# A change to a kernel

A Trainium2 kernel in raw Bass. Each change is traced through the code before it is run; then its result is given, and at the end why.

## The inputs

From the reference program:

~~~python
kernel_name = 'mk_flamingo_gated_d1_seqx_r2_d42bd2'
~~~

The reference program's inputs, by name, type and shape:

~~~text
x: float32 [8, 224, 512]
ctx_1024: float32 [8, 750, 512]
g_xattn: float32 [1]
g_ffn: float32 [1]
L0_xattn_Wq: float32 [512, 512]
L0_xattn_Wkv: float32 [512, 1024]
L0_xattn_Wout: float32 [512, 512]
L0_xattn_gm: float32 [512]
L0_xattn_bm: float32 [512]
L0_xattn_gl: float32 [512]
L0_xattn_bl: float32 [512]
L0_ffn_W_fc: float32 [2048, 512]
L0_ffn_W_proj: float32 [512, 2048]
~~~

## The kernel

This version passes the check below. Parts that the changes do not touch are left out, as marked.

~~~python
from contextlib import ExitStack
import concourse.bass as bass
from concourse import mybir
F32 = mybir.dt.float32
F32R = mybir.dt.float32r
BF16 = mybir.dt.bfloat16
ALU = mybir.AluOpType
ACT = mybir.ActivationFunctionType
AX = mybir.AxisListType
P = 128
EPS = 1e-5
LOWEST = -3.0e38
# ... lines 13 to 15 left out
def flamingo_block(nc, x, ctx_in, g_xattn, g_ffn, Wq, Wkv, Wout, gm, bm, gl, bl, WfcT, WprojT, out):
    B, L, D = x.shape
    T = ctx_in.shape[1]
    F = WfcT.shape[1]
    DH = 64
    HEADS = D // DH
    DC = D // P
    LT = L // 2
    CTX_TILES = 6
    CT = T // CTX_TILES
    TILES = CTX_TILES + 2
    KEYS = T + L
    HALF = (KEYS // 2 + 1) // 2 * 2
    XO = 2
    PAIRS = HEADS // 2
# ... lines 31 to 35 left out
    ROWS = [CT] * CTX_TILES + [LT] * 2
# ... lines 37 to 40 left out
    VF = 6
    VL = TILES - VF
    GROUP_AT = [0, 4 * CT, KEYS]
    PASSES = ((0, 0), (0, 1), (1, 0))
    TG = 512
# ... lines 46 to 61 left out
    with keep:
        def sb(stack, name, shape, dt=F32):
            return stack.enter_context(nc.sbuf_tensor(name, shape, dt))
        def sem(name):
            return keep.enter_context(nc.semaphore(name))
        ident = sb(keep, "ident", [P, P])
        ident_b = sb(keep, "ident_b", [P, P], BF16)
        ones = sb(keep, "ones", [P, DH])
        gate_in = sb(keep, "gate_in", [P, 2])
        gate = sb(keep, "gate", [P, 2])
# ... lines 72 to 85 left out
        score = keep.enter_context(nc.psum_tensor("score", [P, 4, 512], F32))
        work = [keep.enter_context(nc.psum_tensor(f"work{i}", [P, 512], F32)) for i in range(2)]
        maxes = keep.enter_context(nc.psum_tensor("maxes", [P, 512], F32))
        heads_out = keep.enter_context(nc.psum_tensor("heads_out", [P, 512], F32))
# ... lines 90 to 102 left out
        vals = sb(a, "vals", [P, TILES, D])
# ... lines 104 to 106 left out
        on32 = sb(a, "on32", [P, L])
        oT = sb(a, "oT", [P, 2, PAIRS, L], F32R)
        wo = sb(a, "wo", [P, 2, DC, D], F32R)
        xres = sb(a, "xres", [P, 2, D])
# ... lines 111 to 161 left out
        def kq_bank(c, u, first):
            return work[kq_index(c, u, first) % 2]
        def value_bank(t):
# ... lines 165 to 174 stand in the diff
        vec_in = sem("vec_in")
        vec_mm = sem("vec_mm")
# ... lines 177 to 213 left out
        kq_done = sem("kq_done")
        v_mm = sem("v_mm")
        v_done = sem("v_done")
# ... lines 217 to 234 left out
        rden_done = sem("rden_done")
        on_done = sem("on_done")
        ohi_done = sem("ohi_done")
        o_done = sem("o_done")
        wo_mm = sem("wo_mm")
        x1_done = [sem(f"x1_done{i}") for i in range(2)]
# ... lines 241 to 285 left out
        NA = B
# ... lines 287 to 395 left out
        def _(pe):
            def product(bank, lhs, rhs, chunks, passes=PASSES):
                n = 0
                for i, j in passes:
                    for k in range(chunks):
                        mm = pe.matmul(bank, lhs(i, k), rhs(j, k), start=(n == 0),
                                       stop=(n == len(passes) * chunks - 1))
                        n += 1
                return mm
            def transposes(b, g, first=False):
                pe.wait_ge(ln_done, (b - 1) * TILES + 4 * (g + 1))
                for k in range(DC):
                    if g == 1:
                        pe.wait_ge(xlo_done, b * 2 * DC + (k + 1))
                    elif not first:
                        pe.wait_ge(top_done, b * PAIRS * FOLDS - FOLDS - (2 if k < 2 else 0))
                    for t in range(4 * g, 4 * g + 4):
                        at = AT[t] - GROUP_AT[g]
# ... lines 414 to 420 stand in the diff
                        pe.wait_ge(xlo_done, b * 2 * DC + (4, 8)[u])
                    n = kq_index(c, u, first)
                    if n == 8:
                        pe.wait_ge(v_done, b * VF + 5)
                    elif n == 9:
                        pe.wait_ge(v_lat, b * VL + 1)
                    elif n == 10:
# ... lines 428 to 433 stand in the diff
                    ends = XO if with_shift(c, u, first) else 0
                    lo, hi = ((XO - ends, XO + HALF), (XO + HALF, XO + KEYS), (XO + T, XO + KEYS + ends))[u]
                    product(bank[:, 0:hi - lo], lambda i, k: (wk if u < 2 else wq)[:, i, k, cols],
                            lambda i, k: xT[:, i, k, lo:hi], DC).then_inc(kq_mm, 1)
# ... lines 438 to 447 stand in the diff
                else:
                    pe.wait_ge(kq_done, b * 12 + 9)
                product(value_bank(t)[0:ROWS[t], :], lambda i, k: xT[:, i, k, XO + AT[t]:XO + AT[t] + ROWS[t]],
                        lambda i, k: wv[:, i, k, :], DC).then_inc(v_mm, 1)
            def scores(b, p, half, first=False, last=False):
                s = p % 2
                pe.wait_ge(kq_done, b * 12 + (3 * p + 3))
                n = b * PAIRS + p
                for k in (2 * half, 2 * half + 1):
# ... lines 457 to 466 left out
                    for t in (2 * k, 2 * k + 1):
                        for n_, (i, j) in enumerate(PASSES):
                            for e in range(2):
                                rows = slice(e * DH, (e + 1) * DH)
                                mm = pe.matmul(score[0:ROWS[t], 2 * (k % 2) + e, t % 2 * L:(t % 2 + 1) * L],
                                               kst[rows, s, i, AT[t]:AT[t] + ROWS[t]], qst[rows, s, j, :],
                                               start=(n_ == 0), stop=(n_ == 2))
                    mm.then_inc(s_mm, 1)
            def max_transposes(b, p):
                pe.wait_ge(rmax_done, b * PAIRS + (p + 1))
                pe.transpose(maxes[0:QB, 0:P], rmax[:, :], ident[:, :]).then_inc(mxT_mm, 1)
# ... lines 478 to 512 stand in the diff
                bank = z_bank(g, i)
                for k in range(DC):
                    mm = pe.transpose(bank[:, k * P:(k + 1) * P], zt[:, i, k * P:(k + 1) * P], ident[:, :])
                mm.then_inc(zt_mm, 1)
            def up(g, j, lo=0, hi=len(PASSES)):
                n = TOK[g]
# ... lines 519 to 525 stand in the diff
                    pe.wait_ge(relu_done, g * FC + (j - 1))
                pe.wait_ge(*lo_ready(PIECES.index(("up", j))))
                for m in range(lo, hi):
                    w, a_ = PASSES[m]
                    for k in range(DC):
                        mm = pe.matmul(up_bank(j)[:, 0:n], wf[:, w, j, k * P:(k + 1) * P], zT[:, a_, k, 0:n],
                                       start=(m == 0 and k == 0), stop=(m == len(PASSES) - 1 and k == DC - 1))
                if hi == len(PASSES):
                    mm.then_inc(up_mm, 1)
            def down(g, j, ds=range(DC)):
                n = TOK[g]
                pe.wait_ge(h_lo, g * FC + (j + 1))
                if j == 0 and ds[0] == 0:
                    pe.wait_ge(y_done, g * DC)
                pe.wait_ge(*lo_ready(PIECES.index(("down", j))))
                for d in ds:
                    for m, (w, a_) in enumerate(PASSES):
                        mm = pe.matmul(score[:, d, 0:n], wp[:, w, j, d * P:(d + 1) * P], h_part(g, j, a_)[:, 0:n],
                                       start=(j == 0 and m == 0), stop=(j == FC - 1 and m == 2))
                    if j == FC - 1:
# ... lines 546 to 598 stand in the diff
                max_rows(b, 1)
                keys_queries(b, 2, (2,))
# ... lines 601 to 636 stand in the diff
                product(heads_out[:, :], lambda i, k: offsets[:, i, k, at:at + P], lambda i, k: w[:, i, k, :], DC,
                        passes=((0, 0), (1, 0), (0, 1))).then_inc(ready, 1)
            def row_columns(ready, done):
                pe.wait_ge(ready, 1)
                for c in range(DC):
                    mm = pe.transpose(heads_out[:, c * P:(c + 1) * P], vrow[:, c * P:(c + 1) * P], ident[:, :])
                mm.then_inc(done, 1)
            def first_transposes(*ts):
                for t in ts:
# ... lines 646 to 651 left out
                    for k in range(DC):
                        if g == 1 and t == 4:
                            pe.wait_ge(xlo_done, k + 1)
                        mm = pe.transpose(score[:, k, at:at + ROWS[t]], xin[0:ROWS[t], t, k * P:(k + 1) * P],
# ... lines 656 to 661 left out
            def first_keys():
# ... lines 663 to 672 left out
                for k in range(DC):
                    pe.wait_ge(xlo_done, k + 1)
                    mm = pe.matmul(bank, wk[:, 0, k, 0:P], xT[:, 1, k, 0:XO + HALF], start=False, stop=(k == DC - 1))
# ... lines 676 to 691 left out
            pe.wait_ge(kq_done, 4)
# ... lines 693 to 695 left out
            scores(0, 0, 1)
            keys_queries(0, 2, (1,), first=True)
# ... lines 698 to 700 left out
            values(0, 0)
            row_columns(v_row, v_shift_mm)
            values(0, 1)
            pe.wait_ge(v_shift, 1)
            max_transposes(0, 0)
# ... lines 706 to 715 stand in the diff
                for i in range(NT[g]):
                    if i < 2:
                        pe.wait_ge(relu_done, g * FC - 1 + i)
                    elif g > 1:
                        pe.wait_ge(fin_done, T0[min(g - 1, SMALL - 1)])
                    group_transpose(g, i)
            def last_down(at, n, bank, back, after):
# ... lines 723 to 725 left out
                for j in range(FC):
                    for m, (w, a_) in enumerate(PASSES):
                        mm = pe.matmul(score[:, bank, 0:n], wp[:, w, j, d * P:(d + 1) * P],
                                       h_part(FINAL, j, a_)[:, at:at + n],
                                       start=(j == 0 and m == 0), stop=(j == FC - 1 and m == 2))
                    if j == FC - 1:
                        mm.then_inc(y_mm, 1)
                    if j == after:
                        unit_back(back)
            def spikes_back(g, *tiles):
# ... lines 736 to 739 left out
                for i in tiles:
# ... lines 741 to 743 left out
                    for k in range(DC):
                        mm = pe.transpose(bank[:, k * P:(k + 1) * P], spikes[:, k * n + i * P:k * n + (i + 1) * P],
                                          ident_b[:, :])
                    mm.then_inc(spkT_mm, 1)
            def unit_back(u):
# ... lines 749 to 751 left out
                last = spikes[:, d * TG + at:d * TG + at + n]
# ... lines 753 to 755 left out
                for i in range(n // P):
                    tile = slice(i * P, (i + 1) * P)
                    if u == 0:
                        mm = pe.transpose(bank[:, tile], last[:, tile], ident_b[:, :])
                    else:
                        for k in range(5):
                            mm = pe.matmul(bank[:, tile], step_spikes(u)[:, k, tile] if k < 4 else last[:, tile],
# ... lines 763 to 842 left out
        def _(act):
            def copy_scores(b, p, *steps, first=False):
                if not first and steps[0] == 0:
                    act.wait_ge(pv_mm, b * PAIRS + (p - 1))
                    act.wait_ge(dsum_done, b * PAIRS + (p - 1))
                for k in steps:
                    act.wait_ge(s_mm, (b * PAIRS + p) * STEPS_S + (k + 1))
                    r = ROWS[2 * k]
                    for e in range(2):
                        act.activation(probs[0:r, (2 * p + e) % 4, 2 * k * L:(2 * k + 2) * L],
                                       score[0:r, 2 * (k % 2) + e, 0:2 * L], ACT.Copy).then_inc(s_copied, 1)
            def exponentials(b, h):
                act.wait_ge(sub_done, b * HEADS + (h + 1))
                act.activation(probs[0:CT, h % 4, 0:CTX_TILES * L], probs[0:CT, h % 4, 0:CTX_TILES * L], ACT.Exp)
                act.activation(probs[0:LT, h % 4, CTX_TILES * L:], probs[0:LT, h % 4, CTX_TILES * L:],
                               ACT.Exp).then_inc(exp_done, 1)
# ... lines 859 to 883 left out
            def variances(b, g):
                act.wait_ge(mv_done, b * TILES + 4 * (g + 1))
                act.activation(nmu[:, 4 * g:4 * g + 4], mv[:, 4 * g:4 * g + 4, 0], ACT.Copy, scale=-1.0)
                if g == 0:
                    act.activation(ve[:, 0:4], mv[:, 0:4, 1], ACT.Identity, bias=eps[:, 0:1]).then_inc(ve_done, 1)
                else:
                    act.activation(ve[:, 4:6], mv[:, 4:6, 1], ACT.Identity, bias=eps[:, 0:1])
                    act.activation(ve[:, 6:8], mv[:, 6:8, 1], ACT.Identity, bias=eps[:, 1:2],
                                   scale=1.0 + EPS).then_inc(ve_done, 1)
            def layer_norm(b, g):
                act.wait_ge(rstd_done, (b - 1) * 2 + (g + 1))
                for t in range(4 * g, 4 * g + 4):
                    r = ROWS[t]
                    act.activation(xin[0:r, t, :], xin[0:r, t, :], ACT.Identity, bias=nmr[0:r, t:t + 1],
                                   scale=rstd[0:r, t:t + 1]).then_inc(ln_done, 1)
            def copy_values(b, *ts):
                act.wait_ge(pv_mm, b * PAIRS)
                for t in ts:
                    act.wait_ge(v_mm, b * TILES + (t + 1))
                    act.activation(vals[0:ROWS[t], t, :], value_bank(t)[0:ROWS[t], :], ACT.Copy).then_inc(v_done, 1)
# ... lines 904 to 917 left out
            def heads_hi(b, p):
                act.wait_ge(on_done, b * PAIRS + (p + 1))
                act.wait_ge(wo_mm, b * 2)
                act.activation(oT[:, 0, p, :], on32[:, :], ACT.Identity,
                               bias=shift[:, 2, p, 0:1]).then_inc(ohi_done, 1)
            def group_hi(g, *tiles):
                for i in tiles:
                    act.wait_ge(zt_mm, T0[g] + (i + 1))
                    act.activation(zT[:, 0, :, i * P:(i + 1) * P],
                                   z_bank(g, i).rearrange("p (k r) -> p k r", k=DC),
                                   ACT.Copy).then_inc(z_hi, 1)
            def split_weights(*pieces):
                for n in pieces:
                    act.wait_ge(fw_in[n % SLOTS], 16 * (n // SLOTS + 1))
                    act.activation(piece(n, 0), stage(n), ACT.Copy).then_inc(fw_hi, 1)
# ... lines 933 to 941 left out
            def relus(g, *js):
                n = TOK[g]
                for j in js:
                    act.wait_ge(up_mm, g * FC + (j + 1))
                    if j < 2:
                        act.wait_ge(h_hi, g * FC)
                    else:
                        act.wait_ge(h_hi, g * FC + (j - 1))
                    act.activation(relu[:, j % 2, 0:n], up_bank(j)[:, 0:n], ACT.Relu).then_inc(relu_done, 1)
            def squares(g, j):
# ... lines 952 to 957 left out
                elif g < FINAL:
# ... lines 959 to 986 stand in the diff
                squares(0, 0)
                exponentials(b, 6)
                relus(0, 2)
                split_weights(5)
                exponentials(b, 7)
                squares(0, 1)
                relus(0, 3)
                act.wait_ge(last_sum, 4)
                act.wait_ge(pv_done, NA * PAIRS - 1)
                split_weights(6)
                squares(0, 2)
                heads_hi(b, 2)
                relus(0, 4)
                heads_hi(b, 3)
                act.wait_ge(pv_done, NA * PAIRS)
                split_weights(7, 8, 9)
                squares(0, 3)
                relus(0, 5)
                split_weights(10, 11)
                squares(0, 4)
# ... lines 1007 to 1055 stand in the diff
                        act.wait_ge(wk_in[k // 2], 16)
                    else:
# ... lines 1058 to 1060 left out
            def take_row(ready, done):
                act.wait_ge(ready, 1)
                act.activation(vrow[:, :], heads_out[:, :], ACT.Copy).then_inc(done, 1)
# ... lines 1064 to 1068 left out
            act.dma_start(xin[EVEN:CT, 0:4, :], first_tiles(0, 4)[EVEN:CT]).then_inc(ends_in[0], 16)
# ... lines 1070 to 1110 left out
            act.activation(gate[:, :], gate_in[:, :], ACT.Tanh).then_inc(gate_half, 1)
            act.wait_ge(w_lo[2], DC)
            act.wait_ge(w_lo[3], DC)
            copy_values(0, 0)
            act.wait_ge(v_shift_mm, 1)
            act.activation(shift[:, 2, :, 0:1], heads_out[:, :].rearrange("p (c r) -> p c r", c=DC)[:, :, LT:LT + 1],
                           ACT.Copy).then_inc(v_shift, 1)
            copy_values(0, 1)
# ... lines 1119 to 1125 stand in the diff
            last_batch(NA - 1)
            def take_y(g):
# ... lines 1128 to 1131 left out
                for d in range(DC):
                    act.wait_ge(y_mm, g * DC + (d + 1))
                    act.activation(y_at(g)[:, d * n:(d + 1) * n], score[:, d, 0:n], ACT.Copy).then_inc(y_done, 1)
# ... lines 1135 to 1175 left out
        def _(dve):
            def folds(b, p, *steps):
                n = (b * PAIRS + p) * FOLDS
                for k in steps:
                    dve.wait_ge(s_copied, (b * PAIRS + p) * COPIES + (2 * k + 2))
                    r = ROWS[2 * k]
                    for e in range(2):
                        other = probs[0:r, (2 * p + e) % 4, 0:2 * L] if k == 1 else top[0:r, e, :]
                        if k > 1:
                            dve.wait_ge(top_done, n + (2 * k - 3 + e))
                        dve.tensor_tensor(top[0:r, e, :], score[0:r, 2 * (k % 2) + e, 0:2 * L], other,
                                          ALU.max).then_inc(top_done, 1)
            def maxima(b, p):
                n = b * PAIRS + p
                squares = maxes[:, 0:2 * L]
                dve.wait_ge(top_done, n * FOLDS + FOLDS)
                dve.tensor_tensor(mx[:, :, :], top[:, :, 0:L], top[:, :, L:2 * L], ALU.max).then_inc(mx_done, 1)
                dve.wait_ge(mx_done, n + 1)
                dve.transpose(squares, mx[:, :, :].rearrange("p e l -> p (e l)")).then_inc(mxs_done, 1)
                dve.wait_ge(mxs_done, n + 1)
                dve.tensor_reduce(rmax[:, :], squares.rearrange("p (j a) -> p j a", a=SQ), AX.X,
                                  ALU.max).then_inc(rmax_done, 1)
            def query_maxima(b, p):
                dve.wait_ge(mxT_mm, b * PAIRS + (p + 1))
                four = maxes[0:QB, 0:P].rearrange("p (o i a) -> p o a i", o=1, a=SQ).to_broadcast([QB, P // SQ, SQ, P // SQ])
                dve.tensor_reduce(qmax[0:QB, :].rearrange("p (o a) -> p o a", a=SQ), four, AX.X,
                                  ALU.max).then_inc(qmax_done, 1)
# ... lines 1203 to 1206 left out
            def subtract(b, h):
                if h % 2 == 0:
                    row_maxima(b, h // 2)
                    dve.wait_ge(mrow_done, b * PAIRS + (h // 2 + 1))
                e = h % 2
                v = probs[0:CT, h % 4, :].rearrange("p (t l) -> p t l", t=TILES)
                row = maxes[0:CT, e * L:(e + 1) * L].rearrange("p (o l) -> p o l", o=1)
                dve.tensor_tensor(v, v, row.to_broadcast([CT, TILES, L]), ALU.subtract).then_inc(sub_done, 1)
            def kq_lo_parts(b, c, *us, first=False):
                s = c % 2
                for u in us:
                    bank = kq_bank(c, u, first)
                    dve.wait_ge(kq_hi, b * 12 + (kq_index(c, u, first) + 1))
                    if u < 2:
                        parts = ((0, HALF, 0),) if u == 0 else ((HALF, T, 0), (T, KEYS, 1))
# ... lines 1222 to 1227 left out
                    else:
                        dve.scalar_tensor_tensor(qst[:, s, 1, :], bank[:, 0:L], shift[:, 1, c, 1:2],
                                                 qst[:, s, 0, :].bitcast(F32),
                                                 ALU.add, ALU.subtract).then_inc(kq_done, 1)
            def latent_values(b, t):
                dve.wait_ge(pv_mm, b * PAIRS)
                dve.wait_ge(v_mm, b * TILES + (t + 1))
                dve.tensor_tensor(vals[0:LT, t, :], value_bank(t)[0:LT, :], vrow[0:LT, :],
                                  ALU.add).then_inc(v_lat, 1)
            def last_sums(b):
                v = probs[:, 2:4, :]
                dve.wait_ge(exp_done, b * HEADS + HEADS)
                dve.tensor_tensor(top[0:CT], v[0:CT, :, 0:2 * L], v[0:CT, :, 2 * L:4 * L], ALU.add).then_inc(last_sum, 1)
                dve.wait_ge(last_sum, 1)
                dve.tensor_tensor(top[0:CT], top[0:CT], v[0:CT, :, 4 * L:6 * L], ALU.add).then_inc(last_sum, 1)
                dve.wait_ge(last_sum, 2)
                dve.tensor_tensor(top[0:LT], top[0:LT], v[0:LT, :, 6 * L:8 * L], ALU.add).then_inc(last_sum, 1)
# ... lines 1245 to 1258 stand in the diff
                                         oT[:, 0, p, :].bitcast(F32), ALU.add, ALU.subtract).then_inc(o_done, 1)
            def statistics(b, go):
                ts = range(4 * go, 4 * go + 4)
                for t in ts:
                    dve.wait_ge(x_in[t], b * 16)
                    dve.bn_stats(bn[0:ROWS[t], t, :], xin[0:ROWS[t], t, :]).then_inc(bn_done, 1)
                dve.wait_ge(bn_done, b * TILES + (ts[-1] + 1))
                dve.tensor_copy(tick[:, 0:1], halfneg[:, 0:1])
                for t in ts:
                    dve.bn_aggr(mv[0:ROWS[t], t, :], bn[0:ROWS[t], t, :]).then_inc(mv_done, 1)
            def first_statistics(i):
# ... lines 1270 to 1273 left out
                for t in ts:
                    dve.bn_stats(bn[0:ROWS[t], t, :], xin[0:ROWS[t], t, :]).then_inc(bn_done, 1)
# ... lines 1276 to 1287 left out
            def lo_chunks(b, g):
                for k in range(DC):
                    dve.wait_ge(xhi_done, b * 2 * DC + (g * DC + k + 1))
                    parts = ((0, 4 * CT, 0),) if g == 0 else ((4 * CT, T, 0), (T, KEYS, 2))
                    at = GROUP_AT[g]
                    for lo, hi, v in parts:
                        ins = dve.scalar_tensor_tensor(xT[:, 1, k, XO + lo:XO + hi], score[:, k, lo - at:hi - at],
                                                       gain[:, v, k:k + 1],
# ... lines 1296 to 1305 stand in the diff
                for i in range(NT[g]):
                    dve.bn_stats(bn[:, i, :], zt[:, i, :]).then_inc(g_bn, 1)
# ... lines 1308 to 1311 left out
            def group_lo(g, *tiles):
                for i in tiles:
                    dve.wait_ge(z_hi, T0[g] + (i + 1))
                    dve.tensor_tensor(zT[:, 1, :, i * P:(i + 1) * P],
                                      z_bank(g, i).rearrange("p (k r) -> p k r", k=DC),
                                      zT[:, 0, :, i * P:(i + 1) * P].bitcast(F32),
                                      ALU.subtract).then_inc(z_lo, 1)
            def split_weights(*pieces):
                for n in pieces:
                    dve.wait_ge(fw_hi, n + 1)
                    dve.tensor_tensor(piece(n, 1), stage(n), piece(n, 0).bitcast(F32),
                                      ALU.subtract).then_inc(fw_lo, 1)
            def h_lo_part(g, j):
                n = TOK[g]
                dve.wait_ge(h_done, g * FC + (j + 1))
                dve.wait_ge(h_hi, g * FC + (j + 1))
# ... lines 1328 to 1333 stand in the diff
                kq_lo_parts(b, 2, 2)
# ... lines 1335 to 1359 stand in the diff
                last_sums(b)
                normalise(b, 2)
# ... lines 1362 to 1432 stand in the diff
                    dve.scalar_tensor_tensor(w[:, 1, k, :], staged[i][:, k, :], QSCALE if i == 1 else 1.0,
                                             w[:, 0, k, :].bitcast(F32), ALU.mult, ALU.subtract).then_inc(w_lo[i], 1)
            dve.memset(ones[:, :], 1.0).then_inc(const_ready, 1)
# ... lines 1436 to 1442 left out
            for i in range(2):
                dve.tensor_copy(tick[:, 1 + i:2 + i], halfneg[:, 0:1]).then_inc(x1_done[i], 1)
# ... lines 1445 to 1464 left out
            dve.tensor_tensor(offsets[:, 1, :, 0:LT], dshift[:, :].rearrange("p (k o) -> p k o", o=1)
                              .to_broadcast([P, DC, LT]), offsets[:, 0, :, 0:LT].bitcast(F32),
                              ALU.subtract).then_inc(dshift_done, 1)
# ... lines 1468 to 1470 left out
            kq_lo_parts(0, 1, 2, first=True)
            folds(0, 0, 2, 3)
            kq_lo_parts(0, 2, 0, first=True)
            maxima(0, 0)
            kq_lo_parts(0, 2, 1, first=True)
            query_maxima(0, 0)
            subtract(0, 0)
            folds(0, 1, 1)
            subtract(0, 1)
# ... lines 1480 to 1490 stand in the diff
                if g < FINAL:
                    n = DC * TOK[g] // 2
# ... lines 1493 to 1736 left out
~~~

## The check

Each version is built for the chip and then run in the instruction-level simulator with its race detector on. The run must end, and the outputs must be finite and agree with the reference within bounds. A version can fail by a data race, a semaphore race, a deadlock, NaN or inf, wrong values, a read of memory that it has not written, or a refusal by the build. The simulator fills memory that was never written with NaN and refuses most reads of bytes that still belong to an earlier tile. The race detector takes semaphore waits and drains, with what follows from them, as order. Queue order serves between TensorE's matmuls and transposes, except in the row-tile case below; on another engine it does not order a compute instruction's write after an earlier compute instruction's read, whatever the distance. It also counts as data races, when nothing orders them, two engines on one PSUM bank and 32-partition quadrant, reads included; two matmuls from different row tiles of one tiling mode into one bank and quadrant; and two Pool instructions in which different Q7 cores both read or both write the same 16 partitions, the cores being counted from each operand's start partition. A wait on an engine's compute instruction covers its earlier compute instructions. Most reads of SBUF or PSUM bytes last written under another tensor's name are refused, padding included.

## Change 1, to the kernel above

~~~diff
--- before.py
+++ after.py
@@ -165,10 +165,16 @@
             return work[(t + t // VF) % 2]
         def tile_bank(t):
             return score[:, t % 4, :]
-        def out_bank(b, i):
-            return (heads_out, maxes)[i][:, :] if isinstance(b, int) else work[i][:, :]
+        def out_bank(i, last):
+            return (heads_out, maxes)[i][:, :] if last else work[i][:, :]
         def up_bank(j):
             return work[j % 2]
+        def attend_at(p):
+            return heads_out[:, p % 2 * L:p % 2 * L + L]
+        def totals_at(p, last):
+            if p == PAIRS - 1 and not last:
+                return heads_out[:, 0:L]
+            return maxes[:, p % 2 * L:p % 2 * L + L]
         ident_ready = sem("ident_ready")
         const_ready = sem("const_ready")
         small_in = sem("small_in")
@@ -414,7 +420,7 @@
                         mm = pe.transpose(score[:, k, at:at + ROWS[t]], xin[0:ROWS[t], t, k * P:(k + 1) * P],
                                           ident[0:ROWS[t], 0:ROWS[t]])
                     mm.then_inc(tr_done, 1)
-            def keys_queries(b, c, us=range(3), first=False):
+            def keys_queries(b, c, us=range(3), first=False, after_out=True):
                 cols = slice(c * P, (c + 1) * P)
                 for u in us:
                     if c == 0 and u < 2:
@@ -428,6 +434,8 @@
                         pe.wait_ge(v_lat, b * VL + 2)
                     elif n == 11:
                         pe.wait_ge(kq_done, b * 12 + 10)
+                    elif n < 2 and after_out:
+                        pe.wait_ge(x1_done[n], b)
                     elif n >= 2 or not first:
                         pe.wait_ge(kq_done, b * 12 + (n - 1))
                     bank = kq_bank(c, u, first)
@@ -438,10 +446,7 @@
             def values(b, t):
                 if t < 2:
                     pe.wait_ge(kq_done, b * 12 + (7 + t))
-                elif t < 4:
-                    pe.wait_ge(v_done, b * VF + (t - 1))
                 elif t < 6:
-                    pe.wait_ge(x1_done[t - 4], b + 1)
                     pe.wait_ge(v_done, b * VF + (t - 1))
                 elif t == 6:
                     pe.wait_ge(v_done, b * VF + 6)
@@ -478,35 +483,40 @@
             def max_rows(b, p):
                 pe.wait_ge(qmax_done, b * PAIRS + (p + 1))
                 pe.matmul(maxes[:, 2 * L:2 * L + QB], qmax[:, :], ident[:, 0:QB], start=True, stop=True).then_inc(mxb_mm, 1)
-            def attend(b, p, bank=heads_out):
+            def attend(b, p):
+                bank = attend_at(p)
                 pe.wait_ge(v_done, b * VF + VF)
-                if bank is heads_out:
-                    pe.wait_ge(on_done, b * PAIRS + p)
+                if p > 1 or not isinstance(b, int) or b > 0:
+                    pe.wait_ge(on_done, b * PAIRS + (p - 1))
                 pe.wait_ge(exp_done, b * HEADS + (2 * p + 2))
                 for t in range(TILES):
                     if t >= VF:
                         pe.wait_ge(v_lat, b * VL + (t - VF + 1))
                     for e in range(2):
                         h = 2 * p + e
-                        mm = pe.matmul(bank[e * DH:(e + 1) * DH, 0:L], vals[0:ROWS[t], t, h * DH:(h + 1) * DH],
+                        mm = pe.matmul(bank[e * DH:(e + 1) * DH, :], vals[0:ROWS[t], t, h * DH:(h + 1) * DH],
                                        probs[0:ROWS[t], h % 4, t * L:(t + 1) * L],
                                        start=(t == 0), stop=(t == TILES - 1))
                 mm.then_inc(pv_mm, 1)
-            def totals(b, p, bank=heads_out):
-                if bank is heads_out:
+            def totals(b, p, last=False):
+                bank = totals_at(p, last)
+                if p < PAIRS - 1 or not last:
                     pe.wait_ge(dsum_done, b * PAIRS + (p + 1))
                 else:
                     pe.wait_ge(last_sum, 4)
+                if p == PAIRS - 1 and not last:
+                    pe.wait_ge(on_done, b * PAIRS + p)
                 for e in range(2):
-                    mm = pe.matmul(bank[e * DH:(e + 1) * DH, L:2 * L], ones[0:CT, :],
+                    mm = pe.matmul(bank[e * DH:(e + 1) * DH, :], ones[0:CT, :],
                                    dsum[0:CT, (2 * p + e) % 4, :], start=True, stop=True)
                 mm.then_inc(pv_done, 1)
-            def out_projection(b, last):
-                pe.wait_ge(o_done, b * PAIRS + PAIRS)
-                for i in range(2):
+            def out_projection(b, *parts, last=False):
+                for i in parts:
+                    if i == 0:
+                        pe.wait_ge(o_done, b * PAIRS + PAIRS)
                     if not last:
-                        pe.wait_ge(v_done, b * VF + (VF + i + 3))
-                    product(out_bank(b, i)[0:LT, :], lambda m, p: oT[:, m, p, i * LT:(i + 1) * LT],
+                        pe.wait_ge(kq_done, b * 12 + (23 + i))
+                    product(out_bank(i, last)[0:LT, :], lambda m, p: oT[:, m, p, i * LT:(i + 1) * LT],
                             lambda k, p: wo[:, k, p, :], PAIRS).then_inc(wo_mm, 1)
             def group_transpose(g, i):
                 pe.wait_ge(z_done, T0[g] + (i + 1))
@@ -519,7 +529,7 @@
                 if lo > 0:
                     pass
                 elif g == 0 and j < 2:
-                    pe.wait_ge(kq_done, NA * 12 - 1 + j)
+                    pe.wait_ge(x1_done[j], NA)
                 elif j < 2:
                     pe.wait_ge(relu_done, g * FC)
                 else:
@@ -546,53 +556,8 @@
                         mm.then_inc(y_mm, 1)
                     elif d == DC - 1:
                         mm.then_inc(down_mm, 1)
-            def batch(b):
-                values(b, 4)
-                values(b, 5)
-                max_transposes(b, 1)
-                keys_queries(b, 2, (2,))
-                values(b, 6)
-                max_rows(b, 1)
-                values(b, 7)
-                attend(b, 0)
-                totals(b, 0)
-                scores(b, 2, 0)
-                keys_queries(b, 3, (0,))
-                scores(b, 2, 1)
-                keys_queries(b, 3, (1, 2))
-                transposes(b + 1, 0)
-                attend(b, 1)
-                max_transposes(b, 2)
-                transposes(b + 1, 1)
-                keys_queries(b + 1, 0, (0,))
-                max_rows(b, 2)
-                scores(b, 3, 0)
-                keys_queries(b + 1, 0, (1,))
-                scores(b, 3, 1)
-                totals(b, 1)
-                keys_queries(b + 1, 0, (2,))
-                keys_queries(b + 1, 1, (0,))
-                attend(b, 2)
-                keys_queries(b + 1, 1, (1,))
-                max_transposes(b, 3)
-                keys_queries(b + 1, 1, (2,))
-                max_rows(b, 3)
-                scores(b + 1, 0, 0)
-                totals(b, 2)
-                keys_queries(b + 1, 2, (0, 1))
-                scores(b + 1, 0, 1)
-                attend(b, 3)
-                values(b + 1, 0)
-                values(b + 1, 1)
-                max_transposes(b + 1, 0)
-                totals(b, 3)
-                scores(b + 1, 1, 0)
-                max_rows(b + 1, 0)
-                values(b + 1, 2)
-                values(b + 1, 3)
-                scores(b + 1, 1, 1)
-                out_projection(b, False)
-            def last_batch(b):
+            def batch(b, first=False):
+                values(b, 3)
                 values(b, 4)
                 max_transposes(b, 1)
                 values(b, 5)
@@ -601,36 +566,86 @@
                 values(b, 6)
                 values(b, 7)
                 attend(b, 0)
+                scores(b, 2, 0)
+                attend(b, 1)
                 totals(b, 0)
+                scores(b, 2, 1)
+                keys_queries(b, 3, (0,))
+                keys_queries(b, 3, (1,))
+                max_transposes(b, 2)
+                keys_queries(b, 3, (2,))
+                max_rows(b, 2)
+                transposes(b + 1, 0)
+                if not first:
+                    out_projection(b - 1, 0)
+                transposes(b + 1, 1)
+                if not first:
+                    out_projection(b - 1, 1)
+                scores(b, 3, 0)
+                attend(b, 2)
+                totals(b, 1)
+                scores(b, 3, 1)
+                keys_queries(b + 1, 0, (0,), after_out=not first)
+                keys_queries(b + 1, 0, (1,), after_out=not first)
+                max_transposes(b, 3)
+                keys_queries(b + 1, 0, (2,))
+                max_rows(b, 3)
+                keys_queries(b + 1, 1)
+                scores(b + 1, 0, 0)
+                attend(b, 3)
+                totals(b, 2)
+                scores(b + 1, 0, 1)
+                keys_queries(b + 1, 2, (0, 1))
+                max_transposes(b + 1, 0)
+                values(b + 1, 0)
+                max_rows(b + 1, 0)
+                values(b + 1, 1)
+                scores(b + 1, 1, 0)
+                totals(b, 3)
+                values(b + 1, 2)
+                scores(b + 1, 1, 1)
+            def last_batch(b):
+                values(b, 3)
+                values(b, 4)
+                max_transposes(b, 1)
+                values(b, 5)
+                max_rows(b, 1)
+                keys_queries(b, 2, (2,))
+                values(b, 6)
+                values(b, 7)
+                attend(b, 0)
                 scores(b, 2, 0)
+                attend(b, 1)
+                totals(b, 0)
+                scores(b, 2, 1)
                 keys_queries(b, 3, (0,))
-                scores(b, 2, 1)
-                keys_queries(b, 3, (1, 2))
+                keys_queries(b, 3, (1,))
+                max_transposes(b, 2)
+                keys_queries(b, 3, (2,))
+                max_rows(b, 2)
                 for i in range(4):
                     pe.wait_ge(top_done, (b * PAIRS + 2) * FOLDS + (4 if i < 2 else 6))
                     group_transpose(0, i)
-                max_transposes(b, 2)
-                attend(b, 1)
-                max_rows(b, 2)
+                out_projection(b - 1, 0, 1)
+                scores(b, 3, 0, last=True)
+                attend(b, 2)
                 totals(b, 1)
-                scores(b, 3, 0, last=True)
+                scores(b, 3, 1)
                 up(0, 0)
-                scores(b, 3, 1)
                 up(0, 1)
                 up(0, 2, 0, 2)
                 max_transposes(b, 3)
                 up(0, 2, 2, 3)
                 max_rows(b, 3)
-                attend(b, 2)
                 up(0, 3)
                 up(0, 4)
-                attend(b, 3, maxes)
+                attend(b, 3)
                 totals(b, 2)
-                totals(b, 3, maxes)
+                totals(b, 3, last=True)
                 up(0, 5)
                 pe.wait_ge(top_done, NA * PAIRS * FOLDS)
                 down(0, 0)
-                out_projection(b, True)
+                out_projection(b, 0, 1, last=True)
                 for j in range(1, UPS - LAG):
                     down(0, j)
             def row_product(w, at, ready):
@@ -706,10 +721,10 @@
             scores(0, 1, 0)
             max_rows(0, 0)
             values(0, 2)
-            values(0, 3)
             scores(0, 1, 1)
             pe.wait_ge(w_lo[3], DC)
-            with pe.Fori(0, NA - 1) as b:
+            batch(0, first=True)
+            with pe.Fori(1, NA - 1) as b:
                 batch(b)
             last_batch(NA - 1)
             def group_transposes(g):
@@ -959,28 +974,30 @@
                     act.wait_ge(down_mm, g * (FC - 1) + (j - 2))
                 act.activation(h_part(g, j, 0), relu[:, j % 2, 0:n], ACT.Square).then_inc(h_hi, 1)
             def last_batch(b):
+                copy_scores(b, 1, 2, 3)
                 copy_values(b, 3)
+                copy_values(b, 4)
                 exponentials(b, 1)
-                copy_values(b, 4, 5)
+                copy_values(b, 5)
                 kq_hi_parts(b, 2, 2)
                 group_variances(0)
                 exponentials(b, 2)
                 exponentials(b, 3)
                 group_norm(0)
                 copy_scores(b, 2, 0, 1)
-                kq_hi_parts(b, 3, 0)
                 copy_scores(b, 2, 2, 3)
-                kq_hi_parts(b, 3, 1, 2)
+                kq_hi_parts(b, 3, 0, 1, 2)
                 heads_hi(b, 0)
                 group_hi(0, 0, 1, 2, 3)
+                exponentials(b, 4)
                 split_weights(0)
+                exponentials(b, 5)
+                split_weights(1)
                 copy_scores(b, 3, 0, 1)
-                split_weights(1, 2)
-                relus(0, 0)
+                split_weights(2)
                 copy_scores(b, 3, 2, 3)
                 split_weights(3)
-                exponentials(b, 4)
-                exponentials(b, 5)
+                relus(0, 0)
                 heads_hi(b, 1)
                 split_weights(4)
                 relus(0, 1)
@@ -1007,49 +1024,45 @@
                 split_weights(12, 13)
                 squares(0, 5)
             def batch(b):
+                copy_scores(b, 1, 2, 3)
                 copy_values(b, 3)
+                copy_values(b, 4)
                 exponentials(b, 1)
-                copy_values(b, 4, 5)
+                copy_values(b, 5)
+                variances(b + 1, 0)
                 kq_hi_parts(b, 2, 2)
-                variances(b + 1, 0)
                 variances(b + 1, 1)
                 layer_norm(b + 1, 0)
                 exponentials(b, 2)
+                exponentials(b, 3)
                 copy_scores(b, 2, 0, 1)
-                exponentials(b, 3)
-                kq_hi_parts(b, 3, 0)
+                layer_norm(b + 1, 1)
+                copy_scores(b, 2, 2, 3)
+                kq_hi_parts(b, 3, 0, 1, 2)
+                hi_chunks(b + 1, 0, 0, 1, 2, 3)
+                exponentials(b, 4)
+                hi_chunks(b + 1, 1, 0, 1, 2, 3)
+                exponentials(b, 5)
                 heads_hi(b, 0)
-                copy_scores(b, 2, 2, 3)
-                layer_norm(b + 1, 1)
-                kq_hi_parts(b, 3, 1)
-                hi_chunks(b + 1, 0, 0)
-                kq_hi_parts(b, 3, 2)
-                hi_chunks(b + 1, 0, 1, 2, 3)
-                hi_chunks(b + 1, 1, 0, 1, 2, 3)
-                kq_hi_parts(b + 1, 0, 0)
                 copy_scores(b, 3, 0, 1)
-                exponentials(b, 4)
-                kq_hi_parts(b + 1, 0, 1)
-                copy_scores(b, 3, 2)
-                exponentials(b, 5)
-                copy_scores(b, 3, 3)
+                copy_scores(b, 3, 2, 3)
+                kq_hi_parts(b + 1, 0, 0, 1)
+                heads_hi(b, 1)
                 kq_hi_parts(b + 1, 0, 2)
-                heads_hi(b, 1)
-                kq_hi_parts(b + 1, 1, 0, 1, 2)
+                exponentials(b, 6)
+                kq_hi_parts(b + 1, 1, 0)
+                exponentials(b, 7)
+                kq_hi_parts(b + 1, 1, 1, 2)
                 copy_scores(b + 1, 0, 0, 1)
-                exponentials(b, 6)
-                exponentials(b, 7)
-                copy_scores(b + 1, 0, 2)
+                copy_scores(b + 1, 0, 2, 3)
                 kq_hi_parts(b + 1, 2, 0)
                 heads_hi(b, 2)
-                copy_scores(b + 1, 0, 3)
                 kq_hi_parts(b + 1, 2, 1)
                 copy_values(b + 1, 0, 1)
+                exponentials(b + 1, 0)
                 copy_scores(b + 1, 1, 0, 1)
                 heads_hi(b, 3)
                 copy_values(b + 1, 2)
-                exponentials(b + 1, 0)
-                copy_scores(b + 1, 1, 2, 3)
             def split_hi(i, w, *ks):
                 for k in ks:
                     if i == 0:
@@ -1119,7 +1132,6 @@
             copy_scores(0, 1, 0, 1, first=True)
             copy_values(0, 2)
             exponentials(0, 0)
-            copy_scores(0, 1, 2, 3, first=True)
             act.wait_ge(v_shift, 1)
             with act.Fori(0, NA - 1) as b:
                 batch(b)
@@ -1245,14 +1257,14 @@
                 dve.wait_ge(last_sum, 3)
                 dve.tensor_tensor(dsum[0:CT, 2:4, :], top[0:CT, :, 0:L], top[0:CT, :, L:2 * L],
                                   ALU.add).then_inc(last_sum, 1)
-            def normalise(b, p, bank=heads_out):
+            def normalise(b, p, last=False):
                 dve.wait_ge(pv_done, b * PAIRS + (p + 1))
                 n = b * PAIRS + p
                 if p > 0:
                     dve.wait_ge(o_done, n)
-                dve.reciprocal(on32[:, :], bank[:, L:2 * L]).then_inc(rden_done, 1)
+                dve.reciprocal(on32[:, :], totals_at(p, last)).then_inc(rden_done, 1)
                 dve.wait_ge(rden_done, n + 1)
-                dve.tensor_tensor(on32[:, :], bank[:, 0:L], on32[:, :], ALU.mult).then_inc(on_done, 1)
+                dve.tensor_tensor(on32[:, :], attend_at(p), on32[:, :], ALU.mult).then_inc(on_done, 1)
             def heads_lo(b, p):
                 dve.wait_ge(ohi_done, b * PAIRS + (p + 1))
                 dve.scalar_tensor_tensor(oT[:, 1, p, :], on32[:, :], shift[:, 2, p, 0:1],
@@ -1296,10 +1308,10 @@
                                                        xT[:, 0, k, XO + lo:XO + hi].bitcast(F32),
                                                        ALU.mult, ALU.subtract)
                     ins.then_inc(xlo_done, 1)
-            def gated_residual(b, i):
+            def gated_residual(b, i, last=False):
                 dve.wait_ge(wo_mm, b * 2 + (i + 1))
                 dve.wait_ge(res_in[i], b * 16 + 16)
-                dve.scalar_tensor_tensor(xres[0:LT, i, :], out_bank(b, i)[0:LT, :], gate[0:LT, 0:1],
+                dve.scalar_tensor_tensor(xres[0:LT, i, :], out_bank(i, last)[0:LT, :], gate[0:LT, 0:1],
                                          xres[0:LT, i, :], ALU.mult, ALU.add).then_inc(x1_done[i], 1)
             def group_moments(g):
                 dve.wait_ge(zt_in, g * 16 + 16)
@@ -1328,6 +1340,7 @@
                 dve.tensor_tensor(h_part(g, j, 1), h32[:, j % 2, 0:n], h_part(g, j, 0).bitcast(F32),
                                   ALU.subtract).then_inc(h_lo, 1)
             def last_batch(b):
+                maxima(b, 1)
                 query_maxima(b, 1)
                 group_moments(0)
                 subtract(b, 2)
@@ -1335,25 +1348,27 @@
                 subtract(b, 3)
                 latent_values(b, 6)
                 latent_values(b, 7)
+                folds(b, 2, 1)
                 normalise(b, 0)
-                folds(b, 2, 1)
-                kq_lo_parts(b, 3, 0)
                 folds(b, 2, 2, 3)
                 maxima(b, 2)
-                kq_lo_parts(b, 3, 1, 2)
+                kq_lo_parts(b, 3, 0, 1)
+                query_maxima(b, 2)
                 heads_lo(b, 0)
-                query_maxima(b, 2)
+                kq_lo_parts(b, 3, 2)
+                subtract(b, 4)
                 group_lo(0, 0, 1, 2, 3)
-                subtract(b, 4)
                 subtract(b, 5)
+                gated_residual(b - 1, 0)
+                gated_residual(b - 1, 1)
                 folds(b, 3, 1)
                 normalise(b, 1)
                 folds(b, 3, 2, 3)
                 maxima(b, 3)
+                heads_lo(b, 1)
                 query_maxima(b, 3)
                 split_weights(4)
                 subtract(b, 6)
-                heads_lo(b, 1)
                 subtract(b, 7)
                 h_lo_part(0, 0)
                 split_weights(5)
@@ -1362,71 +1377,70 @@
                 split_weights(6)
                 heads_lo(b, 2)
                 h_lo_part(0, 1)
-                normalise(b, 3, maxes)
+                normalise(b, 3, last=True)
                 heads_lo(b, 3)
                 h_lo_part(0, 2)
                 split_weights(7, 8, 9)
                 h_lo_part(0, 3)
-                gated_residual(b, 0)
+                gated_residual(b, 0, last=True)
                 split_weights(10, 11)
-                gated_residual(b, 1)
+                gated_residual(b, 1, last=True)
                 h_lo_part(0, 4)
                 split_weights(12, 13)
                 h_lo_part(0, 5)
-            def batch(b):
+            def batch(b, first=False):
+                maxima(b, 1)
                 statistics(b + 1, 0)
                 query_maxima(b, 1)
+                subtract(b, 2)
                 kq_lo_parts(b, 2, 2)
+                subtract(b, 3)
+                latent_values(b, 6)
+                latent_values(b, 7)
                 statistics(b + 1, 1)
-                latent_values(b, 6)
-                subtract(b, 2)
-                latent_values(b, 7)
-                subtract(b, 3)
+                folds(b, 2, 1)
                 normalise(b, 0)
-                folds(b, 2, 1)
-                heads_lo(b, 0)
-                kq_lo_parts(b, 3, 0)
                 folds(b, 2, 2, 3)
                 maxima(b, 2)
-                kq_lo_parts(b, 3, 1)
-                lo_chunks(b + 1, 0)
+                kq_lo_parts(b, 3, 0, 1)
                 query_maxima(b, 2)
                 kq_lo_parts(b, 3, 2)
+                subtract(b, 4)
+                lo_chunks(b + 1, 0)
+                subtract(b, 5)
+                if not first:
+                    gated_residual(b - 1, 0)
                 lo_chunks(b + 1, 1)
-                subtract(b, 4)
+                if not first:
+                    gated_residual(b - 1, 1)
+                heads_lo(b, 0)
+                folds(b, 3, 1)
+                normalise(b, 1)
+                folds(b, 3, 2, 3)
+                maxima(b, 3)
                 kq_lo_parts(b + 1, 0, 0)
-                folds(b, 3, 1)
-                subtract(b, 5)
+                heads_lo(b, 1)
                 kq_lo_parts(b + 1, 0, 1)
-                normalise(b, 1)
-                folds(b, 3, 2)
+                query_maxima(b, 3)
+                subtract(b, 6)
                 kq_lo_parts(b + 1, 0, 2)
-                folds(b, 3, 3)
-                maxima(b, 3)
                 kq_lo_parts(b + 1, 1, 0)
-                heads_lo(b, 1)
-                query_maxima(b, 3)
+                subtract(b, 7)
                 kq_lo_parts(b + 1, 1, 1, 2)
-                subtract(b, 6)
-                subtract(b, 7)
                 folds(b + 1, 0, 1)
                 normalise(b, 2)
-                folds(b + 1, 0, 2)
+                folds(b + 1, 0, 2, 3)
+                maxima(b + 1, 0)
                 kq_lo_parts(b + 1, 2, 0)
                 heads_lo(b, 2)
                 kq_lo_parts(b + 1, 2, 1)
-                folds(b + 1, 0, 3)
-                maxima(b + 1, 0)
                 query_maxima(b + 1, 0)
-                normalise(b, 3)
                 subtract(b + 1, 0)
                 folds(b + 1, 1, 1)
+                normalise(b, 3)
+                subtract(b + 1, 1)
                 heads_lo(b, 3)
-                subtract(b + 1, 1)
                 folds(b + 1, 1, 2, 3)
-                gated_residual(b, 0)
-                maxima(b + 1, 1)
-                gated_residual(b, 1)
             def split_lo(i, w, *ks):
                 for k in ks:
                     dve.wait_ge(w_hi, i * DC + (k + 1))
@@ -1480,11 +1494,11 @@
             dve.wait_ge(gate_half, 1)
             dve.tensor_scalar(gate[:, 1:2], gate[:, 1:2], 1.0 / STEPS, None, ALU.mult).then_inc(gate_ready, 1)
             folds(0, 1, 2, 3)
-            maxima(0, 1)
             dve.wait_ge(gate_ready, 1)
             dve.wait_ge(v_row, 1)
             dve.wait_ge(v_shift, 1)
-            with dve.Fori(0, NA - 1) as b:
+            batch(0, first=True)
+            with dve.Fori(1, NA - 1) as b:
                 batch(b)
             last_batch(NA - 1)
             def neuron_step(g, u, k):
~~~

### Trace

1. Hunks in order.
 - Helpers: `out_bank(i, last)` gives work[i] or heads_out/maxes. `attend_at(p)` is half p%2 of heads_out. `totals_at` is half p%2 of maxes, or heads_out[:, 0:L] for p=3 when not last.
 - `keys_queries`: n<2 waits on `x1_done[n]`, unless `after_out` is false.
 - `values`: the x1_done wait for t=4, 5 goes.
 - `attend`, `totals`, `out_projection`: new banks; waits on on_done, dsum_done/last_sum and kq_done.
 - `up`: j<2 waits x1_done[j] ≥ NA.
 - PE `batch`/`last_batch`: reordered. out_projection(b-1) moves into batch b, each totals moves one attend later, and batch 0 is peeled.
 - ACT: batches reordered; copy_scores(b,1,2,3) moves to the batch start.
 - DVE: `normalise` and `gated_residual` get `last`; batches reordered, batch 0 peeled, maxima(b,1) moved to the batch start.

2. Work banks around the moved projection. Does out_projection(b-1, i) overwrite a live work bank? It waits `kq_done, b * 12 + (23 + i)` with its own b one lower, which is b*12+11 and b*12+12 for the running batch. Those are the completions of kq indices 10 (work[0]) and 11 (work[1]), the last users. The next user is keys_queries(b+1, 0, u), with wait x1_done[n] ≥ b+1. The prologue `tick` copies put 1 on each x1_done, and gated_residual(0..b-1) adds b, so the count b+1 is exactly that of gated_residual(b-1). For the peeled batch, `after_out=False` falls to `kq_done, b * 12 + (n - 1)`, which is 11 and 12 with b=1. In `last_batch`, x1_done[j] ≥ NA is met by gated_residual(NA-2): 1+(NA-1). Closed.

3. Value banks. value_bank gives work 0,1,0,1,0,1,1,0 for t=0..7. For t=3, 4, 5 the wait is v_done ≥ b*6+(t-1), the copy of t-2, the previous user of that bank. The lost x1_done wait is not needed, since the projection no longer sits between values 3 and 4. Closed.

4. heads_out in the loop. Is normalise(b,0) reading the bank while attend(b,1) writes it? PE order is attend(b,0), scores, attend(b,1), totals(b,0), and normalise waits pv_done from totals(b,0), so attend(b,1) is covered. attend(b,2) waits on_done ≥ b*4+1 and attend(b,3) waits ≥ b*4+2. totals(b,3) writes heads_out[:, 0:L] after `on_done, b * PAIRS + p`, which is normalise(b,2). Closed within the batch.

5. Across batches: attend(b+1,0) waits only on_done ≥ (b+1)*4-1, which is normalise(b,2), while normalise(b,3) reads both halves. Is it unordered? attend also waits exp_done ≥ (b+1)*8+2, which follows sub_done of subtract(b+1,1). DVE issues `normalise(b, 3)` just before `subtract(b + 1, 1)`, and a wait on a compute instruction covers earlier compute instructions of that engine. Closed.

6. maxes in the loop. totals(b,0) follows attend(b,1), whose exp_done ≥ b*8+4 covers subtract(b,3), the last reader of pair 1's row maxima. The next DVE write is maxima(b,2), after normalise(b,0), whose `dve.wait_ge(rden_done, n + 1)` covers the reciprocal. The same holds for totals(b,1) after attend(b,2) against maxima(b,3), and totals(b,2) after attend(b,3) against maxima(b+1,0). No DVE access to maxes falls between these totals and their normalise. Closed.

7. on32: normalise(b,0) has no o_done wait, and gated_residual(b-1) now comes after it. DVE queue order does not order that write after heads_lo(b-1,3)'s read. After heads_lo(b-1,3) comes folds(b,1,2,3), and its k=3 step waits top_done of the k=2 folds issued after heads_lo. That covers it. oT is held by heads_hi's `wo_mm, b * 2`, which is out_projection(b-1,1). Closed.

8. Progress. heads_hi(b,0) on ACT waits for out_projection(b-1,1), which needs transposes(b+1,1), so lo_chunks(b+1,0) and ACT's hi_chunks(b+1,0), issued earlier. DVE normalise(b,0) follows folds(b,2,1), fed by copy_scores(b,2,0,1) and scores(b,2,0), the latter ahead of attend(b,1) on PE. In the tail, normalise(b,3) needs totals(b,3), after scores(b+1,1,0); its predecessor folds(b+1,1,1) is fed by ACT before heads_hi(b,3). No cycle appears in the printed engines. In last_batch, group_moments(0) precedes gated_residual(NA-2); the DMA lines filling `zt` are left out, so their dependence on the x1 stores cannot be settled here.

9. Last batch, pairs 2 and 3. PE runs
 `attend(b, 3)`, `totals(b, 2)`, `totals(b, 3, last=True)`
 back to back. totals(b,2) writes `totals_at(2, False)` = maxes[:, 0:L] and increments pv_done to b*4+3. totals(b,3,last=True) writes `totals_at(3, True)` = maxes[:, L:2L]. On DVE, normalise(b,2) waits pv_done ≥ b*4+3 and then runs `dve.reciprocal(on32[:, :], totals_at(p, last))`, reading maxes[:, 0:L].
 Question: what keeps totals(b,3) off that bank during this read? Its branch is `pe.wait_ge(last_sum, 4)`; the on_done wait is guarded by `p == PAIRS - 1 and not last`, so it is skipped.

10. Could last_sum provide the order? DVE issues `last_sums(b)` before `normalise(b, 2)`, so last_sum=4 says nothing about the reciprocal. attend(b,3) waited only on_done ≥ b*4+2, which is normalise(b,1). In the other direction, normalise(b,2) waits for totals(b,2), not totals(b,3). So the PE write and the DVE read are unordered. Columns differ, but both cover partitions 0 to 127 of one bank; the Trainium skill's PSUM page says a write by TensorE and a VectorE read collide on the same bank and quadrant even at disjoint columns. The earlier layout kept pair 2 in heads_out and pair 3 in maxes, which needed no wait here. The fault stands.

11. Remaining places: out_projection(b,0,1,last=True) writes heads_out and maxes after o_done ≥ b*4+4, so after normalise(b,3) and heads_lo(b,3). gated_residual(last=True) reads the same banks after wo_mm. up(0,0) and up(0,1) take work banks after gated_residual(NA-2). These close.

12. Weighing. The steady loop is consistently ordered. The certain fault is in last_batch: `totals(b, 3, last=True)` writes maxes with no order against normalise(b,2)'s reciprocal of maxes, whichever runs first. The detector, which goes by semaphore order, should report it when the last batch is reached. A hang through the unprinted DMA code is only possible. The forecast is a data race on a PSUM bank.

Verdict before the run: it fails with a data race (chance of passing: 4 in 100).

### Result

The version deadlocked.

~~~text
DeadlockException: Deadlock detected!
simulate(): machine quiescent with 61 timeline(s) still parked — deadlock:
  core 0 I-168: parked on SemWait { wait: SyncWait { sync_type: semaphore, id: 186, ant_name: Some("x1_done0"), wait_mode: sem_ge_imm, wait_value: Some(8), wait_reg: None }, receive_overhead_ns: 0 }
  core 0 I-2363: parked on SemWait { wait: SyncWait { sync_type: semaphore, id: 160, ant_name: Some("kq_done"), wait_mode: sem_ge_imm, wait_value: Some(96), wait_reg: None }, receive_overhead_ns: 29 }
  core 0 I-5189: parked on SemWait { wait: SyncWait { sync_type: semaphore, id: 185, ant_name: Some("wo_mm"), wait_mode: sem_ge_imm, wait_value: Some(14), wait_reg: None }, receive_overhead_ns: 8 }
~~~

## Trying a fix

Three of 61 parked timelines are printed. With NA 8, `kq_done` 96 is the wait of `out_projection(6, 1)` on PE (6*12+24), `wo_mm` 14 is `heads_hi(7, 0)` on ACT, and `x1_done0` 8 is some waiter on `gated_residual(6, 0)`, likely in left-out code. In DVE's `last_batch` the change put `heads_lo(b, 0)` ahead of `kq_lo_parts(b, 3, 2)`, the 96th increment. `heads_lo` needs `heads_hi`, that needs the projection, and that needs the increment: a cycle. The increment must come first, as in `batch`; lowering PE's count would expose the live work bank. Steps 9 and 10 name a second fault, hidden here: `totals(b, 3, last=True)` writes maxes unordered with the reciprocal of pair 2. It must wait for that normalise too.

~~~diff
--- before.py
+++ after.py
@@ -505,5 +505,5 @@
                 else:
                     pe.wait_ge(last_sum, 4)
-                if p == PAIRS - 1 and not last:
+                if p == PAIRS - 1:
                     pe.wait_ge(on_done, b * PAIRS + p)
                 for e in range(2):
@@ -1355,6 +1355,6 @@
                 kq_lo_parts(b, 3, 0, 1)
                 query_maxima(b, 2)
+                kq_lo_parts(b, 3, 2)
                 heads_lo(b, 0)
-                kq_lo_parts(b, 3, 2)
                 subtract(b, 4)
                 group_lo(0, 0, 1, 2, 3)
~~~

The 96th `kq_done` now needs only PE's product and ACT's `kq_hi_parts`, both ahead of the cycle, so the projection, `heads_hi` and `heads_lo` follow. The added wait is for on_done 31, from `normalise(7, 2)`, which needs only `totals(7, 2)`, issued earlier on PE, so it closes no new cycle. The remaining risk is a race or a count in the left-out DMA and Pool code that the deadlock hid. A pass is more likely than not. Chance of passing: 70 in 100.

The patched version passed the check.

The run confirms that both hunks together pass; no hunk was run alone, so the added wait's need rests on the code, and nothing was run on a chip. The patch cures the cycle; `totals(b, 3, last=True)` can no longer overlap `normalise(b, 2)`. The wait of DVE in `heads_lo(b, 0)` is not among the three printed; it follows from the code and from the two printed waits on `kq_done` and `wo_mm`. The forecast's "needs only `totals(7, 2)`" is false: that normalise also waits `o_done`, behind `last_sums(b)`. So is "needs only PE's product and ACT's `kq_hi_parts`": `query_maxima(b, 2)` is queued ahead.

## Why change 1 failed

Each engine's stream is taken in order, so a wait blocks everything queued behind it, even work that is ready. Before the change `last_batch` ran `kq_lo_parts(b, 3, 1, 2)` before `heads_lo(b, 0)`, and the previous projection ended the previous batch. A chip would hang too; the Trainium skill's hang page names unsatisfiable semaphore waits as a cause.

The trace in hindsight. Step 8 went wrong: "No cycle appears in the printed engines." It traced `heads_hi(b,0)` in the steady `batch`, where DVE issues `kq_lo_parts(b, 3, 2)` well before `heads_lo(b, 0)`, and for `last_batch` looked only at the `zt` loads. That `last_batch` kept the same safe order was assumed. Step 2 had worked out the projection's counts, but used them only for bank reuse; with `act.wait_ge(wo_mm, b * 2)` they close the loop.

The race of steps 9 and 10 follows from the code but lies after the hang, so it was never seen in a run. The patched version orders it with the `on_done` wait. Step 12's forecast that the detector would report this race is false: the run parks first, and the only hang that step weighed was one through the unprinted DMA code. Step 1's "each totals moves one attend later" is false for pair 3, whose total still comes before the next attend; nothing rests on it.

To carry over. When work of one batch is moved into the next, trace its new waits through every engine separately in each written version of the batch that holds it, checking that no engine queues the awaited increment behind a wait that needs that work's result, directly or through another engine.
